# A change to a kernel

A Trainium2 kernel in raw Bass. Each change is traced through the code before it is run; then its result is given, and at the end why.

## The inputs

The reference program's inputs, by name, type and shape:

~~~text
x: float32 [8, 256, 512]
cond_2048: float32 [8, 512]
L0_cond_Wq: float32 [256, 256]
L0_cond_Wk: float32 [256, 256]
L0_cond_Wv: float32 [256, 256]
L0_cond_b: float32 [1]
L0_ffn_gate_W_packed: int32 [4096, 256]
L0_ffn_gate_scales: float32 [4096, 16]
L0_ffn_up_W_packed: int32 [4096, 256]
L0_ffn_up_scales: float32 [4096, 16]
L0_ffn_down_W_packed: int32 [512, 2048]
L0_ffn_down_scales: float32 [512, 128]
~~~

## The kernel

This version passes the check below.

~~~python
from contextlib import ExitStack
import concourse.bass as bass
import numpy as np
from concourse import mybir
P = 128
B, C, T = 8, 256, 512
F = 4096
NHEAD, DH = 16, 16
CK = C // P
TT = T // P
BLOCK = 32
QUADS = NHEAD // 4
UNIT_HEADS = P // DH
HALF = 64
SLOTS = NHEAD // 2
SEED_ROW = 48
MAX_ROW = 51
STACK_ROWS = 53
SEED_Q = 1024.0
MASK_K = 32768.0
MAX_K = 16.0
SCORE_SCALE = DH ** -0.5
Y_SCALE = 64.0
W_SCALE = 64.0
I_SCALE = 64.0
CODE_SCALE = 2.0 ** 14
UNITS = F // P
GROUP = 4
CHUNKS = B * C // 512
STEPS = CHUNKS * UNITS
RING = 2 * GROUP
IN_RING = GROUP + 1
AHEAD_UNITS = 3
LAST_CHUNK = (CHUNKS - 1) * UNITS
LAST_SHARED = LAST_CHUNK // GROUP - 1
SOLO = 2
WORDS = 2 * P + 2 * P + 256
DQ_STEPS = 5
STACK_DMAS = 10
MAX_DMAS = 4
def build(nc, x, mask, bias, wq, wk, wv, packed, scales, out):
    f32, f16, u32 = mybir.dt.float32, mybir.dt.float16, mybir.dt.uint32
    ALU, ACT, AX = mybir.AluOpType, mybir.ActivationFunctionType, mybir.AxisListType
    ctx = ExitStack()
    with ctx:
        def sb(name, shape, dt):
            return ctx.enter_context(nc.sbuf_tensor(name, shape, dt))
        def ps(name, shape, dt):
            return ctx.enter_context(nc.psum_tensor(name, shape, dt))
        def sem(name):
            return ctx.enter_context(nc.semaphore(name))
        y_hi = sb("y_hi", [P, TT, 4 * C], f16)
        y_lo = sb("y_lo", [P, TT, 4 * C], f16)
        w_ring = sb("w_ring", [P, RING, 2, 2, WORDS], f16)
        dq_packed = sb("dq_packed", [P, 2, WORDS // 2], u32)
        dq_scales = sb("dq_scales", [P, 2, WORDS], f32)
        dq_code = sb("dq_code", [P, 2, WORDS // 2], u32)
        dq_sign = sb("dq_sign", [P, 2, WORDS // 2], u32)
        dq_w = sb("dq_w", [P, 2, WORDS], f32)
        w_dram = nc.dram_tensor("w_parts", [UNITS, P, 2, 2, WORDS], f16, kind="Internal").ap()
        big = sb("big", [P, 8192], f32)
        p_exp = big[:, :].rearrange("p (k e i q) -> p k e i q", k=TT, e=2, i=2)
        acc = sb("acc", [P, 4, T], f32)
        stack = NHEAD * T
        wide = sb("wide", [P, 3 * stack], f16)
        q_stack = wide[:, 0:stack].rearrange("p (b s q) -> p b s q", b=2, q=T)
        k_stack = wide[:, stack:2 * stack].rearrange("p (b s q) -> p b s q", b=2, q=T)
        v_words = TT * NHEAD * 32
        v_rows = wide[:, 2 * stack:2 * stack + 2 * v_words].bitcast(f32).rearrange(
            "p (k h d) -> p k h d", k=TT, h=NHEAD)
        parts = wide[:, 2 * stack + 2 * v_words:].rearrange("p (u n q) -> p u n q", u=2, q=T)
        qk = [[[parts[:, u, 2 * s + i, :] for i in range(2)] for u in range(2)] for s in range(2)]
        small = sb("small", [P, 2560], f32)
        x_in = small[:, 0:1024].rearrange("p (k t) -> p k t", k=CK)
        w_parts = [[small[:, 1024 + i * 512:1024 + (i + 1) * 512].bitcast(f16).rearrange(
            "p (e k o) -> p e k o", e=2, k=CK)[:, e] for e in range(2)] for i in range(3)]
        gelu = sb("gelu", [P, 2, T], f32)
        inter = sb("inter", [P, T], f32)
        av_sb = sb("av_sb", [P, T], f32)
        y_f = sb("y_f", [P, TT, 64], f32)
        y_rec = sb("y_rec", [P, TT, 4], f32)
        maxima = sb("maxima", [P, 2, 16], f32)
        max_rows = [sb("max_hi", [16, P], f16), sb("max_lo", [16, P], f16)]
        ident = sb("ident", [P, P], f32)
        any_key = sb("any_key", [P, B], f32)
        any_now = sb("any_now", [P, 1], f32)
        in_hi = sb("in_hi", [P, IN_RING, T], f16)
        in_lo = sb("in_lo", [P, IN_RING, T], f16)
        x_parts = [sb("x_hi", [P, 2, T], f16), sb("x_lo", [P, 2, T], f16)]
        w_proj = [big[:, 6400 + i * 512:6400 + (i + 1) * 512].rearrange("p (k o) -> p k o", k=CK) for i in range(3)]
        mask_all = big[:, 0:B * T]
        mask_b = big[0:B, 4096:4608]
        mask_s = big[0:B, 4608:5120]
        any_b = big[0:B, 5120:5121]
        bias_b = big[0:B, 5121:5122]
        bias_s = big[0:B, 5122:5123]
        bias_hi = big[0:B, 5124:5125].bitcast(f16)[:, 0:1]
        bias_lo = big[0:B, 5125:5126]
        seed = big[0:B, 5632:5632 + 768].bitcast(f16).rearrange("b (r t) -> b r t", r=3)
        seed_dram = nc.dram_tensor("seed_rows", [B, 3, T], f16, kind="Internal").ap()
        qk_dram = nc.dram_tensor("qk_parts", [2, 4, DH, UNIT_HEADS, T], f16, kind="Internal").ap()
        psum = ps("psum", [P, 8, 512], f32)
        p_score, p_max, p_av, p_misc = psum[:, 0:4, :], psum[:, 4:6, :], psum[:, 6, :], psum[:, 7, :]
        def gate_bank(u):
            return psum[:, 0 if u > LAST_CHUNK and u % 2 else 2, :]
        def up_bank(u):
            return psum[:, 1 if u > LAST_CHUNK and u % 2 else 3, :]
        def out_bank(j, r):
            return psum[:, 2 + r % 2 if j < LAST_SHARED else 4 + r, :]
        proj_in = [sem(f"proj_in{i}") for i in range(3)]
        ident_in = sem("ident_in")
        mask_in = sem("mask_in")
        masks_in = sem("masks_in")
        seed_in = sem("seed_in")
        setup = sem("setup")
        fixed = sem("fixed")
        dve_own = sem("dve_own")
        any_set = sem("any_set")
        seed_out = sem("seed_out")
        x_loaded = sem("x_loaded")
        x_hi_s = sem("x_hi_s")
        x_lo_s = sem("x_lo_s")
        wp_hi_s = sem("wp_hi_s")
        wp_lo_s = sem("wp_lo_s")
        qk_proj = sem("qk_proj")
        qk_hi = sem("qk_hi")
        qk_lo = sem("qk_lo")
        v_proj = sem("v_proj")
        v_ready = sem("v_ready")
        qk_out = [sem("qk_out0"), sem("qk_out1")]
        stack_in = [sem("stack_in0"), sem("stack_in1")]
        max_mm = sem("max_mm")
        max_red = sem("max_red")
        max_t = sem("max_t")
        max_hi_s = sem("max_hi_s")
        max_lo_s = sem("max_lo_s")
        max_in = sem("max_in")
        score_mm = sem("score_mm")
        exp_done = sem("exp_done")
        av_done = sem("av_done")
        av_out = sem("av_out")
        y_t = sem("y_t")
        y_rec_s = sem("y_rec_s")
        y_norm = sem("y_norm")
        y_hi_s = sem("y_hi_s")
        y_lo_s = sem("y_lo_s")
        dq_in = [sem("dq_in0"), sem("dq_in1")]
        dq_step = sem("dq_step")
        w_f_s = sem("w_f_s")
        w_hi_s = sem("w_hi_s")
        w_lo_s = sem("w_lo_s")
        acc_in = sem("acc_in")
        w_out = [sem(f"w_out{i}") for i in range(RING)]
        w_in = [sem(f"w_in{i}") for i in range(RING)]
        gate_mm = sem("gate_mm")
        up_mm = sem("up_mm")
        gelu_s = sem("gelu_s")
        inter_s = sem("inter_s")
        in_hi_s = sem("in_hi_s")
        in_lo_s = sem("in_lo_s")
        sum_mm = sem("sum_mm")
        acc_add = sem("acc_add")
        stored = sem("stored")
        act_spare = nc.scalar.alloc_register("act_spare")
        pool_spare = nc.gpsimd.alloc_register("pool_spare")
        block = ctx.enter_context(nc.Block())
        AHEAD = 10
        PLAN = (
            "F1 A2 m A3 m AO m S00 S01 V1a m m S10 V1b V1h m S11 m Y S20 MT MH XH YN m m ML S21 MV A0 m m A1 m "
            "S30 m S31 m Q0a m Q0b m Q0h Q0l",
            "X A2 m S00 m d0 K0a K0b m K0h S01 m S10 m A3 K0l AO m m S11 Y m MT MH ML S20 MV m S21 m Q1a YN m Q1b "
            "Q1h m S30 Q1l A0 m m A1 m S31 m",
            "S00 K1a m S01 m K1b K1h m S10 m F0 K1l S11 m A2 m d1 A3 MT AO m MH m S20 ML Y m S21 MV m V0a YN m "
            "S30 m S31 A0 m m A1 m m",
            "S00 m S01 d2 m A2 m m V0b S10 V0h m m A3 m AO S11 m MT m S20 m Y YN MH m ML U G1 S21 MV m S30 A0 m S31 m "
            "A1 m wh m wl",
        )
        SHARED_PLAN = (
            "S00 m m | A2 V1a | S01 m m | A3 V1b | V1h AO S10 m m | | S11 m m | MT Y MH XH ML YN | S20 m m | A0 MV | "
            "S21 m m | Q0a | S30 m m | A1 Q0b | Q0h S31 m m Q0l | |",
            "X S00 m m | A2 K0a | S01 m m | A3 K0b | K0h AO S10 m m K0l | | S11 m m | MT Y MH ML YN | S20 m m | A0 MV | "
            "S21 m m | Q1a | S30 m m | A1 Q1b | Q1h S31 m m Q1l | |",
            "S00 m m | A2 K1a | S01 m m | A3 K1b | K1h AO S10 m m K1l F0 | | S11 m m | MT Y MH ML YN | S20 m m | A0 MV | "
            "S21 m m | V0a | S30 m m | A1 | S31 m m | |",
            "S00 m m | A2 V0b | V0h S01 m m | A3 | AO S10 m m | | S11 m m | MT Y MH ML YN | S20 m m | A0 MV | S21 m m | | "
            "G1 S30 m m | A1 | S31 m m | |",
        )
        WORK = ("Q0", "K0", "Q1", "K1", "V0", "V1")
        def plan(g, first, last, shared):
            tile = AHEAD + sum(steps.split().count("m") for steps in PLAN[:g])
            for step in (SHARED_PLAN if shared else PLAN)[g].split():
                if step in ("A2", "A3", "AO", "Y", "YN") and first and g == 0:
                    continue
                if step in ("MT", "MH", "ML", "MV") and last and g == QUADS - 1:
                    continue
                if step == "F1" and not first:
                    continue
                if last and (step in ("X", "XH", "F0", "G1") or step[0:2] in WORK and step[0:2] != "V1"):
                    continue
                if step == "m":
                    quad, at = 1 + tile // 16, tile % 16
                    tile += 1
                    if not (last and quad >= QUADS):
                        yield step, (quad, at)
                else:
                    yield step, None
        def of_batch(b, g):
            return (b, g) if g < 4 else (b + 1, g - 4)
        def of_side(side, g):
            return side if g < 4 else 1 - side
        def head_of(g, e, i):
            return 8 * (g // 2) + 4 * e + 2 * (g % 2) + i
        def attention():
            for b in range(B):
                yield b, 0, "any", None
                for g in range(QUADS):
                    for step, arg in plan(g, b == 0, b == B - 1, b >= SOLO):
                        yield b, g, step, arg
            for step in "| A2 | A3 | AO | | Y | YN".split():
                yield B, 0, step, None
        def ffn(c):
            for u in range(UNITS * c, UNITS * (c + 1)):
                for step in ("G0", "G1", "G2", "G3", "U0", "U1", "U2", "U3"):
                    yield u, step, None
                if u >= GROUP and u % GROUP == 0:
                    for r in range(4):
                        for i in range(GROUP):
                            yield u, "D", (u // GROUP - 1, r, i)
            if c == CHUNKS - 1:
                for step in ("G0", "G1"):
                    yield STEPS, step, None
                for r in range(4):
                    for i in range(GROUP):
                        yield STEPS, "D", (STEPS // GROUP - 1, r, i)
        def schedule():
            steps = list(attention())
            ready = [n + 1 for n, (b, g, step, _) in enumerate(steps) if step == "YN" and g == 0 and b >= 2 and b % 2 == 0]
            for b, g, step, arg in steps[:ready[0]]:
                yield "attention", b, g, step, arg
            for c in range(CHUNKS):
                rest = list(ffn(c))
                span = steps[ready[c]:ready[c + 1]] if c < CHUNKS - 1 else []
                left = sum(step == "|" for _, _, step, _ in span)
                for b, g, step, arg in span:
                    yield "attention", b, g, step, arg
                    if step == "|":
                        count = len(rest) // left
                        left -= 1
                        for u, name, part in rest[:count]:
                            yield "ffn", u, None, name, part
                        rest = rest[count:]
                for u, name, part in rest:
                    yield "ffn", u, None, name, part
        def wait_from(eng, sem, value):
            if not isinstance(value, int) or value > 0:
                eng.wait_ge(sem, value)
        def wait_apart(eng, spare, sem, value):
            eng.wait_ge(sem, value)
            eng.reg_mov(spare, 0)
        def group_free(eng, n):
            wait_from(eng, sum_mm, 4 * (n // GROUP - 1))
        def pair(value):
            return float(np.array([value, value], np.float16).view(np.float32)[0])
        def load_x(sp, b):
            sp.dma_start(x_in, x[b].rearrange("(k p) t -> p k t", p=P)).then_inc(x_loaded, 16)
        def load_unit(sp, n):
            wait_from(sp, w_f_s, n - 1)
            sp.dma_start(dq_packed[:, n % 2], packed[n]).then_inc(dq_in[n % 2], 16)
            sp.dma_start(dq_scales[:, n % 2],
                         scales[n].unsqueeze(1).broadcast_to([8, 16, WORDS])).then_inc(dq_in[n % 2], 16)
        def spill_unit(sp, n):
            sp.wait_ge(w_lo_s, n + 1)
            sp.dma_start(w_dram[n], w_ring[:, n % RING]).then_inc(w_out[n % RING], 16)
        def reload_unit(sp, n):
            group_free(sp, n)
            if n < UNITS + RING:
                sp.wait_ge(w_out[n % RING], 16 * (UNITS // RING))
            sp.dma_start(w_ring[:, n % RING], w_dram[n % UNITS]).then_inc(w_in[n % RING], 16)
        def store_rows(sp, c):
            for r in range(4):
                sp.wait_ge(acc_add, 4 * ((c + 1) * UNITS // GROUP - 1) + r + 1)
                sp.dma_start(out[(4 * c + r) * P:(4 * c + r + 1) * P, :], acc[:, r, :]).then_inc(stored, 16)
        def load_rows(sp, c):
            wait_from(sp, stored, 64 * c)
            sp.dma_start(acc[:, :, :], x.rearrange("b (k p) t -> p (b k) t", p=P)[:, 4 * c:4 * c + 4, :]).then_inc(acc_in, 16)
        def store_qk(sp, b, u, side):
            sp.wait_ge(qk_lo, 4 * b + 2 * u + side + 1)
            for n in (2 * side, 2 * side + 1):
                sp.dma_start(qk_dram[u, n].rearrange("r h q -> h r q"), parts[:, u, n]).then_inc(qk_out[u], 16)
        def fill_stack(sp, b, side, u, again):
            sp.wait_ge(qk_out[u], 64 * b + 64)
            if again:
                sp.wait_ge(score_mm, 32 * (b - 2) + 16 * u + 16)
            slots = slice(4 * u, 4 * u + 4)
            for e in range(2):
                r, heads = HALF * e, slice(4 * e, 4 * e + 4)
                sp.dma_start(q_stack[r:r + 32, side, slots, :],
                             qk_dram[u, 0:1, :, heads].broadcast_to([2, DH, 4, T])).then_inc(stack_in[u], 16)
                sp.dma_start(q_stack[r + 32:r + 48, side, slots, :], qk_dram[u, 1, :, heads]).then_inc(stack_in[u], 16)
                sp.dma_start(k_stack[r:r + 32, side, slots, :], qk_dram[u, 2:4, :, heads]).then_inc(stack_in[u], 16)
                sp.dma_start(k_stack[r + 32:r + 48, side, slots, :], qk_dram[u, 2, :, heads]).then_inc(stack_in[u], 16)
                sp.dma_start(k_stack[r + SEED_ROW:r + SEED_ROW + 3, side, slots, :],
                             seed_dram[b].unsqueeze(1).broadcast_to([3, 4, T])).then_inc(stack_in[u], 16)
        def move_max(sp, b, side, g):
            sp.wait_ge(max_lo_s, 4 * b + g + 1)
            for e in range(2):
                for i in range(2):
                    r = HALF * e + MAX_ROW + i
                    sp.dma_start(q_stack[r:r + 1, side, 2 * g:2 * g + 2, :].rearrange(
                        "o h (t q) -> o (h t) q", q=P), max_rows[i][8 * e:8 * e + 8, :]).then_inc(max_in, 16)
        def weight_f(pool, n):
            pool.wait_ge(dq_step, DQ_STEPS * n + DQ_STEPS)
            wait_from(pool, w_lo_s, n)
            nc.gpsimd.tensor_tensor(dq_w[:, :, :], dq_code[:, :, :].bitcast(f16),
                                    dq_scales[:, n % 2].unsqueeze(1).broadcast_to([P, 2, WORDS]),
                                    ALU.mult).then_inc(w_f_s, 1)
        def weight_hi(act, n):
            if n >= RING:
                group_free(act, n)
                act.wait_ge(w_out[n % RING], 16 * (n // RING))
            act.wait_ge(w_f_s, n + 1)
            nc.scalar.activation(w_ring[:, n % RING, 0], dq_w[:, :, :], ACT.Copy,
                                 scale=CODE_SCALE * W_SCALE).then_inc(w_hi_s, 1)
        def weight_lo(dve, n):
            dve.wait_ge(w_hi_s, n + 1)
            nc.vector.scalar_tensor_tensor(out=w_ring[:, n % RING, 1], in0=dq_w[:, :, :], scalar=CODE_SCALE * W_SCALE,
                                           in1=w_ring[:, n % RING, 0], op0=ALU.mult,
                                           op1=ALU.subtract).then_inc(w_lo_s, 1)
        def decode(dve, n, k):
            done, raw = DQ_STEPS * n, dq_packed[:, n % 2]
            if k == 0:
                dve.wait_ge(dq_in[n % 2], 32 * (n // 2) + 32)
                wait_from(dve, w_f_s, n)
            if k < 2:
                nc.vector.tensor_scalar(dq_code[:, k], raw, 9 - 4 * k, 0x0E000E00, ALU.logical_shift_left,
                                        ALU.bitwise_and).then_inc(dq_step, 1)
                nc.vector.tensor_scalar(dq_sign[:, k], raw, 12 - 4 * k, 0x80008000, ALU.logical_shift_left,
                                        ALU.bitwise_and).then_inc(dq_step, 1)
            else:
                dve.wait_ge(dq_step, done + 4)
                nc.vector.tensor_tensor(dq_code[:, :, :], dq_sign[:, :, :], dq_code[:, :, :],
                                        ALU.bitwise_or).then_inc(dq_step, 1)
        @block.sync
        def _(sp):
            load_x(sp, 0)
            for i, w in enumerate((wq, wk, wv)):
                sp.dma_start(w_proj[i], w.rearrange("(k p) o -> p k o", p=P)).then_inc(proj_in[i], 16)
            load_unit(sp, 0)
            load_unit(sp, 1)
            sp.wait_ge(setup, 4)
            sp.wait_ge(fixed, 2)
            sp.dma_start(seed_dram, seed).then_inc(seed_out, 16)
            store_qk(sp, 0, 0, 0)
            store_qk(sp, 0, 0, 1)
            sp.wait_ge(x_lo_s, 1)
            sp.wait_ge(v_proj, 1)
            load_x(sp, 1)
            sp.wait_ge(seed_out, 16)
            fill_stack(sp, 0, 0, 0, False)
            move_max(sp, 0, 0, 0)
            load_rows(sp, 0)
            for kind, b, g, step, arg in schedule():
                if kind == "ffn":
                    u, c = b, b // UNITS
                    if step == "G0" and u < STEPS:
                        if u + AHEAD_UNITS + 1 < UNITS:
                            load_unit(sp, u + AHEAD_UNITS + 1)
                        if UNITS <= u + AHEAD_UNITS + 1 < STEPS:
                            reload_unit(sp, u + AHEAD_UNITS + 1)
                    elif step == "U2" and u + AHEAD_UNITS - 1 < UNITS:
                        for n in range(0 if u == 0 else u + AHEAD_UNITS - 1, u + AHEAD_UNITS):
                            spill_unit(sp, n)
                    elif step == "U0" and c and u % UNITS == 1:
                        store_rows(sp, c - 1)
                    elif step == "G2" and c and u % UNITS == 2:
                        load_rows(sp, c)
                elif step == "X":
                    if b + 2 < B:
                        sp.wait_ge(x_lo_s, b + 2)
                        load_x(sp, b + 2)
                elif step[0:2] in WORK and step[0] != "V" and step[2] == "l":
                    store_qk(sp, b + 1, int(step[1]), "QK".index(step[0]))
                elif step == "F0":
                    fill_stack(sp, b + 1, 1 - b % 2, 0, b > 0)
                elif step == "F1":
                    fill_stack(sp, b, b % 2, 1, False)
                elif step == "G1":
                    fill_stack(sp, b + 1, 1 - b % 2, 1, b > 0)
                elif step == "U" and b < SOLO:
                    load_unit(sp, b + 2)
            store_rows(sp, CHUNKS - 1)
            sp.wait_ge(stored, 64 * CHUNKS)
        @block.gpsimd
        def _(pool):
            for e in range(2):
                nc.gpsimd.memset(k_stack[HALF * e + 32:HALF * e + 64].bitcast(f32), pair(MAX_K)).then_inc(fixed, 1)
                pool.wait_ge(fixed, e + 1)
            nc.gpsimd.memset(v_rows[:, :, :, :], 0.0).then_inc(fixed, 1)
            pool.wait_ge(fixed, 3)
            nc.gpsimd.memset(v_rows[:, :, :, DH:DH + 1], 1.0 / Y_SCALE).then_inc(fixed, 1)
            pool.wait_ge(fixed, 4)
            nc.gpsimd.memset(ident[:, :], 0.0).then_inc(ident_in, 1)
            pool.wait_ge(ident_in, 1)
            nc.gpsimd.affine_select(out=ident[:, :], in_=ident[:, :], compare_op=ALU.not_equal, fill=1.0, base=0,
                                    pattern=[[-1, P]], channel_multiplier=1).then_inc(ident_in, 1)
            def split_y(b, g):
                q = 4 * b + g
                hi, lo = (y[:, :, b % 4 * C + g // 2 * P:b % 4 * C + g // 2 * P + P].rearrange(
                    "p t (e l c) -> p t e l c", e=2, l=2)[:, :, :, g % 2, :] for y in (y_hi, y_lo))
                f = y_f[:, :, :].rearrange("p t (e c) -> p t e c", e=2)
                if b >= 4:
                    pool.wait_ge(up_mm, UNITS * (b // 2 - 1))
                wait_apart(pool, pool_spare, y_norm, q + 1)
                nc.gpsimd.tensor_copy(hi, f).then_inc(y_hi_s, 1)
                wait_apart(pool, pool_spare, y_hi_s, q + 1)
                nc.gpsimd.tensor_tensor(lo, f, hi, ALU.subtract).then_inc(y_lo_s, 1)
            def x_low(b):
                pool.wait_ge(x_hi_s, b + 1)
                nc.gpsimd.tensor_tensor(x_parts[1][:, :, :], x_in, x_parts[0][:, :, :],
                                        ALU.subtract).then_inc(x_lo_s, 1)
            x_low(0)
            weight_f(pool, 0)
            def inter_low(u):
                wait_apart(pool, pool_spare, in_hi_s, u + 1)
                nc.gpsimd.tensor_tensor(in_lo[:, u % IN_RING, :], inter[:, :], in_hi[:, u % IN_RING, :],
                                        ALU.subtract).then_inc(in_lo_s, 1)
            for kind, b, g, step, arg in schedule():
                if kind == "ffn":
                    u = b
                    if step == "G1" and u:
                        inter_low(u - 1)
                    elif step == "U0" and u + AHEAD_UNITS < UNITS:
                        weight_f(pool, u + AHEAD_UNITS)
                elif step == "YN":
                    split_y(*((b, g - 1) if g else (b - 1, 3)))
                elif step == "XH":
                    x_low(b + 1)
                elif step == "d2" and b < SOLO:
                    weight_f(pool, b + 1)
        @block.scalar
        def _(act):
            def qk_part(b, side, u, first, bank):
                n = 4 * b + 2 * u + side
                if not first:
                    act.wait_ge(qk_out[u], 64 * b)
                    if side == 0 and u == 0:
                        act.wait_ge(any_set, b + 1)
                act.wait_ge(qk_proj, n + 1)
                scale = (1.0 if first else 1.0 / W_SCALE) if side else any_now[:, :]
                nc.scalar.activation(qk[side][u][0], bank, ACT.Copy, scale=scale).then_inc(qk_hi, 1)
            def v_part(b, u, first, scale):
                act.wait_ge(v_proj, 2 * b + u + 1)
                if not first:
                    act.wait_ge(av_done, 16 * (b - 1) + 8 * u + 8)
                nc.scalar.activation(v_rows[:, :, u * UNIT_HEADS:(u + 1) * UNIT_HEADS, 0:DH],
                                     p_misc.rearrange("p (k h d) -> p k h d", k=TT, h=UNIT_HEADS),
                                     ACT.Copy, scale=scale).then_inc(v_ready, 1)
            def x_high(b):
                act.wait_ge(x_loaded, 16 * b + 16)
                wait_from(act, v_proj, 2 * b)
                nc.scalar.copy(x_parts[0][:, :, :], x_in).then_inc(x_hi_s, 1)
            def max_part(b, g, first):
                q = 4 * b + g
                act.wait_ge(max_t, q + 1)
                if not (first and g == 0):
                    act.wait_ge(max_in, 16 * MAX_DMAS * q)
                nc.scalar.activation(max_rows[0][:, :], p_misc[0:16, 0:P], ACT.Copy,
                                     scale=-1.0 / MAX_K).then_inc(max_hi_s, 1)
            act.dma_start(mask_all[:, 0:T], mask[0].partition_broadcast(P)).then_inc(mask_in, 16)
            act.dma_start(mask_b, mask).then_inc(seed_in, 16)
            act.dma_start(bias_b, bias.partition_broadcast(B)).then_inc(seed_in, 16)
            act.dma_start(mask_all[:, T:],
                          mask[1:].rearrange("b t -> (b t)").partition_broadcast(P)).then_inc(masks_in, 16)
            act.wait_ge(any_set, 1)
            for u in range(2):
                for side in range(2):
                    qk_part(0, side, u, True, psum[:, 2 * u + side, :])
            act.wait_ge(fixed, 4)
            v_part(0, 0, True, 1.0)
            x_high(0)
            for i in range(3):
                act.wait_ge(proj_in[i], 16)
                nc.scalar.activation(w_parts[i][0], w_proj[i], ACT.Copy, scale=W_SCALE).then_inc(wp_hi_s, 1)
            store_qk(act, 0, 1, 0)
            store_qk(act, 0, 1, 1)
            weight_hi(act, 0)
            max_part(0, 0, True)
            def copy_av(q):
                act.wait_ge(av_done, 4 * q + 4)
                wait_from(act, y_t, q)
                nc.scalar.copy(av_sb[:, :], p_av).then_inc(av_out, 1)
            def gelu_part(u):
                act.wait_ge(gate_mm, u + 1)
                wait_from(act, inter_s, u - 1)
                nc.scalar.activation(gelu[:, u % 2, :], gate_bank(u), ACT.Gelu_apprx_tanh,
                                     scale=1.0 / (Y_SCALE * W_SCALE)).then_inc(gelu_s, 1)
            def inter_high(u):
                act.wait_ge(inter_s, u + 1)
                if u >= IN_RING:
                    act.wait_ge(sum_mm, 4 * ((u - IN_RING) // GROUP + 1))
                nc.scalar.copy(in_hi[:, u % IN_RING, :], inter[:, :]).then_inc(in_hi_s, 1)
            for kind, b, g, step, arg in schedule():
                if kind == "ffn":
                    u = b
                    if step == "G0" and u:
                        inter_high(u - 1)
                    elif step == "G1" and SOLO < u + AHEAD_UNITS - 1 < UNITS:
                        weight_hi(act, u + AHEAD_UNITS - 1)
                    elif step == "G3":
                        gelu_part(u)
                    continue
                q, first = 4 * b + g, b == 0
                if step[0] == "S":
                    k, i = int(step[1]), int(step[2])
                    bank = 2 * i if b < SOLO else 0
                    act.wait_ge(score_mm, 8 * q + 2 * k + i + 1)
                    wait_from(act, av_done, 4 * q - 3 + k)
                    nc.scalar.activation(p_exp[:, k, :, i], p_score[:, bank:bank + 2, :], ACT.Exp,
                                         scale=SCORE_SCALE).then_inc(exp_done, 1)
                elif step == "AO":
                    copy_av(q - 1)
                elif step == "MH":
                    max_part(*of_batch(b, g + 1), False)
                elif step == "MV":
                    nb, ng = of_batch(b, g + 1)
                    move_max(act, nb, of_side(b % 2, g + 1), ng)
                elif step[0:2] in WORK and step[2] == "h":
                    u = int(step[1])
                    if step[0] == "V":
                        v_part(b + 1 - u, u, first and u == 1, 1.0 / W_SCALE)
                    else:
                        qk_part(b + 1, "QK".index(step[0]), u, False, p_misc)
                elif step == "XH":
                    x_high(b + 1)
                elif step == "wh" and b < SOLO:
                    weight_hi(act, b + 1)
        @block.vector
        def _(dve):
            for e in range(2):
                nc.vector.memset(q_stack[HALF * e + 32:HALF * e + 64].bitcast(f32), pair(SEED_Q)).then_inc(setup, 1)
            dve.wait_ge(mask_in, 16)
            nc.vector.reduce_max(any_now[:, :], mask_all[:, 0:T], AX.X).then_inc(any_set, 1)
            dve.wait_ge(seed_in, 32)
            nc.vector.reduce_max(any_b, mask_b, AX.X).then_inc(dve_own, 1)
            nc.vector.tensor_scalar(mask_s, mask_b, 1.0, MASK_K, ALU.subtract, ALU.mult).then_inc(dve_own, 1)
            nc.vector.tensor_scalar(bias_s, bias_b, 1.0 / (SCORE_SCALE * SEED_Q), None, ALU.mult).then_inc(dve_own, 1)
            dve.wait_ge(dve_own, 3)
            nc.vector.tensor_scalar(seed[:, 0, :], mask_s, any_b, None, ALU.mult).then_inc(dve_own, 1)
            nc.vector.tensor_scalar(bias_s, bias_s, any_b, None, ALU.mult).then_inc(dve_own, 1)
            dve.wait_ge(dve_own, 5)
            nc.vector.tensor_copy(bias_hi, bias_s).then_inc(dve_own, 1)
            dve.wait_ge(dve_own, 6)
            nc.vector.tensor_tensor(bias_lo, bias_s, bias_hi, ALU.subtract).then_inc(dve_own, 1)
            nc.vector.tensor_scalar(mask_s, mask_b, 0.0, None, ALU.mult).then_inc(dve_own, 1)
            dve.wait_ge(dve_own, 8)
            nc.vector.tensor_scalar(seed[:, 1, :], mask_s, bias_hi, None, ALU.add).then_inc(setup, 1)
            nc.vector.tensor_scalar(seed[:, 2, :], mask_s, bias_lo, None, ALU.add).then_inc(setup, 1)
            def qk_part(b, side, u, bank, first):
                n = 4 * b + 2 * u + side
                dve.wait_ge(qk_hi, n + 1)
                scale = (1.0 if first else 1.0 / W_SCALE) if side else any_now[:, :]
                nc.vector.scalar_tensor_tensor(out=qk[side][u][1], in0=bank, scalar=scale, in1=qk[side][u][0],
                                               op0=ALU.mult, op1=ALU.subtract).then_inc(qk_lo, 1)
            def reduce_maximum(b, g, n):
                q = 4 * b + g
                if n == 0:
                    wait_from(dve, max_t, q - 1)
                dve.wait_ge(max_mm, 16 * q + n + 1)
                column = 8 * (n % 2) + n // 2
                nc.vector.reduce_max(maxima[:, g % 2, column:column + 1], p_max[:, n % 2, :], AX.X).then_inc(max_red, 1)
            def reduce_pair(b, g, n):
                q = 4 * b + g
                if n == 0:
                    wait_from(dve, max_t, q - 1)
                dve.wait_ge(max_mm, 16 * q + n + 2)
                nc.vector.reduce_max(maxima[:, g % 2, n // 2:n // 2 + 9:8], p_max, AX.X).then_inc(max_red, 2)
            def max_part(b, g):
                q = 4 * b + g
                dve.wait_ge(max_hi_s, q + 1)
                nc.vector.scalar_tensor_tensor(out=max_rows[1][:, :], in0=p_misc[0:16, 0:P], scalar=-1.0 / MAX_K,
                                               in1=max_rows[0][:, :], op0=ALU.mult,
                                               op1=ALU.subtract).then_inc(max_lo_s, 1)
            def normalise(q):
                dve.wait_ge(y_t, q + 1)
                nc.vector.reciprocal(y_rec[:, :, :], y_rows[:, :, :, DH]).then_inc(y_rec_s, 1)
                dve.wait_ge(y_rec_s, q + 1)
                wait_from(dve, y_lo_s, q)
                nc.vector.tensor_tensor(y_f[:, :, :].rearrange("p k (h d) -> p k h d", h=4), y_rows[:, :, :, 0:DH],
                                        y_rec[:, :, :].unsqueeze(3).broadcast_to([P, TT, 4, DH]),
                                        ALU.mult).then_inc(y_norm, 1)
            y_rows = p_av.rearrange("p (k h d) -> p k h d", k=TT, h=4)
            for side, u in ((0, 0), (1, 0), (0, 1), (1, 1)):
                qk_part(0, side, u, psum[:, 2 * u + side, :], True)
            dve.wait_ge(masks_in, 16)
            nc.vector.reduce_max(any_key[:, :], mask_all.rearrange("p (b t) -> p b t", b=B),
                                 AX.X).then_inc(dve_own, 1)
            for i in range(3):
                dve.wait_ge(wp_hi_s, i + 1)
                nc.vector.scalar_tensor_tensor(out=w_parts[i][1], in0=w_proj[i], scalar=W_SCALE, in1=w_parts[i][0],
                                               op0=ALU.mult, op1=ALU.subtract).then_inc(wp_lo_s, 1)
            dve.wait_ge(dve_own, 9)
            nc.vector.tensor_scalar(any_key[:, :], any_key[:, :], 1.0 / W_SCALE, None, ALU.mult).then_inc(dve_own, 1)
            dve.wait_ge(dve_own, 10)
            for k in range(3):
                decode(dve, 0, k)
            for n in range(8):
                reduce_maximum(0, 0, n)
            weight_lo(dve, 0)
            for n in range(8, 16):
                reduce_maximum(0, 0, n)
            max_part(0, 0)
            for n in range(AHEAD):
                reduce_maximum(0, 1, n)
            def inter_part(u):
                dve.wait_ge(gelu_s, u + 1)
                dve.wait_ge(up_mm, u + 1)
                wait_from(dve, in_lo_s, u)
                nc.vector.scalar_tensor_tensor(out=inter[:, :], in0=up_bank(u),
                                               scalar=I_SCALE / (Y_SCALE * W_SCALE),
                                               in1=gelu[:, u % 2, :], op0=ALU.mult, op1=ALU.mult).then_inc(inter_s, 1)
            def add_rows(j, r):
                dve.wait_ge(sum_mm, 4 * j + r + 1)
                if j % (UNITS // GROUP) == 0:
                    dve.wait_ge(acc_in, 16 * (j // (UNITS // GROUP)) + 16)
                else:
                    dve.wait_ge(acc_add, 4 * (j - 1) + r + 1)
                nc.vector.scalar_tensor_tensor(out=acc[:, r, :], in0=out_bank(j, r), scalar=1.0 / (I_SCALE * W_SCALE),
                                               in1=acc[:, r, :], op0=ALU.mult, op1=ALU.add).then_inc(acc_add, 1)
            for kind, b, g, step, arg in schedule():
                if kind == "ffn":
                    u, n = b, b + AHEAD_UNITS
                    if step[0] == "G" and step[1] in "012" and n < UNITS:
                        decode(dve, n, int(step[1]))
                    elif step == "G3" and SOLO < n - 1 < UNITS:
                        weight_lo(dve, n - 1)
                    elif step == "U3":
                        inter_part(u)
                    elif step == "D" and arg[2] == GROUP - 1:
                        add_rows(arg[0], arg[1])
                elif step == "any":
                    if b < B - 1:
                        nc.vector.tensor_copy(any_now[:, :], any_key[:, b + 1:b + 2]).then_inc(any_set, 1)
                elif step == "m":
                    if b < SOLO:
                        reduce_maximum(*of_batch(b, arg[0]), arg[1])
                    elif arg[1] % 2:
                        reduce_pair(*of_batch(b, arg[0]), arg[1] - 1)
                elif step == "ML":
                    max_part(*of_batch(b, g + 1))
                elif step == "YN":
                    normalise(4 * b + g - 1)
                elif step[0:2] in WORK and step[2] == "l":
                    qk_part(b + 1, "QK".index(step[0]), int(step[1]), p_misc, False)
                elif step[0] == "d" and b < SOLO:
                    decode(dve, b + 1, int(step[1]))
                elif step == "wl" and b < SOLO:
                    weight_lo(dve, b + 1)
        @block.tensor
        def _(pe):
            def first_qk(side, u, bank):
                for k in range(CK):
                    last = nc.tensor.matmul(bank, w_proj[side][:, k, u * P:(u + 1) * P], x_in[:, k, :],
                                            start=(k == 0), stop=(k == CK - 1))
                last.then_inc(qk_proj, 1)
            def first_v():
                for t in range(TT):
                    for k in range(CK):
                        last = nc.tensor.matmul(p_misc[:, t * P:(t + 1) * P], x_in[:, k, t * P:(t + 1) * P],
                                                w_proj[2][:, k, 0:P], start=(k == 0), stop=(k == CK - 1))
                last.then_inc(v_proj, 1)
            def project_qk(side, u, k):
                for n, (i, j) in enumerate(((0, 0), (0, 1), (1, 0))):
                    last = nc.tensor.matmul(p_misc, w_parts[side][i][:, k, u * P:(u + 1) * P], x_parts[j][:, k, :],
                                            start=(k == 0 and n == 0), stop=(k == CK - 1 and n == 2))
                if k == CK - 1:
                    last.then_inc(qk_proj, 1)
            def project_v(u, i):
                for t in (2 * i, 2 * i + 1):
                    for k in range(CK):
                        for n, (a, c) in enumerate(((0, 0), (0, 1), (1, 0))):
                            last = nc.tensor.matmul(p_misc[:, t * P:(t + 1) * P], x_parts[a][:, k, t * P:(t + 1) * P],
                                                    w_parts[2][c][:, k, u * P:(u + 1) * P],
                                                    start=(k == 0 and n == 0), stop=(k == CK - 1 and n == 2))
                if i == 1:
                    last.then_inc(v_proj, 1)
            def max_tile(b, side, g, n, b_now):
                if n == 0:
                    pe.wait_ge(stack_in[g // 2], 16 * STACK_DMAS * b + 16 * STACK_DMAS)
                if b_now < SOLO or n % 2 == 0:
                    wait_from(pe, max_red, 16 * (4 * b + g) + n - (1 if b_now < SOLO else 0))
                e, i, t = n % 2, n // 8, n // 2 % 4
                rows, s = slice(HALF * e, HALF * e + MAX_ROW), 2 * g + i
                nc.tensor.matmul(p_max[:, n % 2, :], q_stack[rows, side, s, t * P:(t + 1) * P],
                                 k_stack[rows, side, s, :], start=True, stop=True).then_inc(max_mm, 1)
            def transpose_maxima(b, g):
                pe.wait_ge(max_red, 16 * (4 * b + g) + 16)
                nc.tensor.transpose(p_misc[0:16, 0:P], maxima[:, g % 2, :], ident[:, :]).then_inc(max_t, 1)
            def scores(b, side, g, k, i):
                n = 8 * (4 * b + g) + 2 * k + i
                if k == 0 and i == 0:
                    pe.wait_ge(max_in, 16 * MAX_DMAS * (4 * b + g) + 16 * MAX_DMAS)
                wait_from(pe, exp_done, n - 1 if b < SOLO else n)
                bank = 2 * i if b < SOLO else 0
                for e in range(2):
                    rows, s = slice(HALF * e, HALF * e + STACK_ROWS), 2 * g + i
                    last = nc.tensor.matmul(p_score[:, bank + e, :], k_stack[rows, side, s, k * P:(k + 1) * P],
                                            q_stack[rows, side, s, :], start=True, stop=True)
                last.then_inc(score_mm, 1)
            def product_v(b, g, k):
                q = 4 * b + g
                pe.wait_ge(exp_done, 8 * q + 2 * k + 2)
                if k == 0:
                    pe.wait_ge(v_ready, 2 * b + g // 2 + 1)
                    wait_from(pe, y_norm, q)
                for e in range(2):
                    for i in range(2):
                        r = 64 * e + 32 * i
                        last = nc.tensor.matmul(p_av[r:r + 32, :], v_rows[:, k, head_of(g, e, i), :],
                                                p_exp[:, k, e, i, :], start=(k == 0), stop=(k == TT - 1))
                last.then_inc(av_done, 1)
            def transpose_y(q):
                pe.wait_ge(av_out, q + 1)
                for t in range(TT):
                    last = nc.tensor.transpose(p_av[:, t * P:(t + 1) * P], av_sb[:, t * P:(t + 1) * P], ident[:, :])
                last.then_inc(y_t, 1)
            pe.wait_ge(x_loaded, 16)
            for u in range(2):
                for side in range(2):
                    pe.wait_ge(proj_in[side], 16)
                    first_qk(side, u, psum[:, 2 * u + side, :])
            pe.wait_ge(proj_in[2], 16)
            first_v()
            for n in range(16):
                max_tile(0, 0, 0, n, 0)
            pe.wait_ge(v_ready, 1)
            pe.wait_ge(ident_in, 2)
            transpose_maxima(0, 0)
            for n in range(AHEAD):
                max_tile(0, 0, 1, n, 0)
            def three_products(dst, u, cols, k):
                w, c = w_ring[:, u % RING], u // UNITS % 2
                cols = slice(cols + k // 2 * P, cols + k // 2 * P + P)
                hi, lo = (y[:, k, 512 * c:512 * c + 512] for y in (y_hi, y_lo))
                nc.tensor.matmul(dst, w[:, 0, k % 2, cols], hi, start=(k == 0), stop=False)
                nc.tensor.matmul(dst, w[:, 0, k % 2, cols], lo, start=False, stop=False)
                return nc.tensor.matmul(dst, w[:, 1, k % 2, cols], hi, start=False, stop=(k == TT - 1))
            def wait_bank(u, used, freed):
                if u > LAST_CHUNK:
                    wait_from(pe, freed, u - 1)
                elif u > GROUP and u % GROUP == 1:
                    pe.wait_ge(acc_add, 4 * (u // GROUP - 1) + used + 3)
                else:
                    wait_from(pe, freed, u)
            def gate(u, k):
                if k == 0:
                    if u % UNITS == 0:
                        pe.wait_ge(y_lo_s, 8 * (u // UNITS) + 8)
                    if u < UNITS:
                        pe.wait_ge(w_lo_s, u + 1)
                    else:
                        pe.wait_ge(w_in[u % RING], 16 * (u // RING - UNITS // RING) + 16)
                    wait_bank(u, 0, gelu_s)
                last = three_products(gate_bank(u), u, 0, k)
                if k == TT - 1:
                    last.then_inc(gate_mm, 1)
            def up(u, k):
                if k == 0:
                    wait_bank(u, 1, inter_s)
                last = three_products(up_bank(u), u, 2 * P, k)
                if k == TT - 1:
                    last.then_inc(up_mm, 1)
            def down(j, r, i):
                u = GROUP * j + i
                if i == 0:
                    if r == 0:
                        pe.wait_ge(in_lo_s, GROUP * j + GROUP)
                    if j > LAST_SHARED:
                        pe.wait_ge(acc_add, 4 * (j - 1) + r + 1)
                    elif j < LAST_SHARED:
                        if r < 2:
                            pe.wait_ge((gelu_s, inter_s)[r], GROUP * j + GROUP + 1)
                        else:
                            pe.wait_ge(acc_add, 4 * j + r - 1)
                slot = u % RING - u % 2
                w_hi, w_lo = (w_ring[:, slot:slot + 2, p, u % 2, 4 * P:4 * P + 256] for p in range(2))
                dst, rows, s = out_bank(j, r), slice(r * P, (r + 1) * P), u % IN_RING
                nc.tensor.matmul(dst, in_hi[:, s, rows], w_hi, start=(i == 0), stop=False)
                nc.tensor.matmul(dst, in_hi[:, s, rows], w_lo, start=False, stop=False)
                last = nc.tensor.matmul(dst, in_lo[:, s, rows], w_hi, start=False, stop=(i == GROUP - 1))
                if i == GROUP - 1:
                    last.then_inc(sum_mm, 1)
            misc = None
            for kind, b, g, step, arg in schedule():
                if kind == "ffn":
                    if step == "D":
                        down(*arg)
                    elif b < STEPS:
                        (gate if step[0] == "G" else up)(b, int(step[1]))
                    continue
                q, side = 4 * b + g, b % 2
                if step == "any":
                    misc = (max_lo_s, q + 1)
                elif step[0] == "S":
                    scores(b, side, g, int(step[1]), int(step[2]))
                elif step == "m":
                    nb, ng = of_batch(b, arg[0])
                    if b < SOLO:
                        max_tile(nb, of_side(side, arg[0]), ng, arg[1], b)
                    elif arg[1] % 2:
                        for n in (arg[1] - 1, arg[1]):
                            max_tile(nb, of_side(side, arg[0]), ng, n, b)
                elif step in ("A2", "A3"):
                    product_v(*((b, g - 1) if g else (b - 1, 3)), int(step[1]))
                elif step in ("A0", "A1"):
                    product_v(b, g, int(step[1]))
                elif step == "Y":
                    transpose_y(q - 1)
                elif step == "MT":
                    pe.wait_ge(*misc)
                    transpose_maxima(*of_batch(b, g + 1))
                    misc = (max_lo_s, q + 2)
                elif step[0:2] in WORK and step[2] in "ab":
                    u, piece = int(step[1]), "ab".index(step[2])
                    if piece == 0:
                        pe.wait_ge(*misc)
                    if step == "V1a":
                        pe.wait_ge(wp_lo_s, 3)
                        pe.wait_ge(x_lo_s, b + 1)
                    if step == "Q0a":
                        pe.wait_ge(x_lo_s, b + 2)
                    if step[0] == "V":
                        project_v(u, piece)
                        misc = (v_ready, 2 * (b + 1 - u) + u + 1)
                    else:
                        part = "QK".index(step[0])
                        project_qk(part, u, piece)
                        misc = (qk_lo, 4 * (b + 1) + 2 * u + part + 1)
def by_parity(a, axis):
    shape = a.shape
    a = a.reshape(*shape[:axis], shape[axis] // 256, 128, 2, *shape[axis + 1:])
    return a.swapaxes(axis + 1, axis + 2).reshape(shape)
def kernel(**inputs):
    import concourse.bacc as bacc
    import numpy as np
    from concourse.bass_utils import run_bass_kernel_spmd
    given = {k: np.asarray(v) for k, v in inputs.items()}
    def ffn_units(gate, up, down):
        r = gate.shape[0] // 2
        g, u = (a.reshape(2, r, F // P, P).transpose(2, 1, 0, 3).reshape(F // P, r, 2 * P) for a in (gate, up))
        d = down.reshape(F // 256, r, 2, 256).transpose(0, 2, 1, 3).reshape(F // P, r, 256)
        return np.ascontiguousarray(np.concatenate([g, u, d], axis=2))
    gate_w, up_w = (by_parity(given[f"L0_ffn_{n}_W_packed"], 0).T for n in ("gate", "up"))
    gate_s, up_s = (by_parity(given[f"L0_ffn_{n}_scales"], 0).T for n in ("gate", "up"))
    down_w, down_s = (by_parity(given[f"L0_ffn_down_{n}"], 0).T for n in ("W_packed", "scales"))
    arrays = {
        "x": by_parity(given["x"], 2),
        "mask": by_parity(given["cond_2048"], 1),
        "bias": given["L0_cond_b"],
        "wq": given["L0_cond_Wq"].T,
        "wk": given["L0_cond_Wk"].T,
        "wv": given["L0_cond_Wv"].T,
        "packed": np.ascontiguousarray(ffn_units(gate_w, up_w, down_w).view(np.uint16)[:, :, ::2]).view(np.uint32),
        "scales": ffn_units(gate_s, up_s, down_s),
    }
    arrays = {k: np.ascontiguousarray(v) for k, v in arrays.items()}
    nc = bacc.Bacc("TRN2", target_bir_lowering=False, num_devices=1)
    args = {k: nc.dram_tensor(k, v.shape, mybir.dt.from_np(v.dtype), kind="ExternalInput").ap()
            for k, v in arrays.items()}
    out = nc.dram_tensor("out", (B * C, T), mybir.dt.float32, kind="ExternalOutput").ap()
    build(nc, out=out, **args)
    r = run_bass_kernel_spmd(nc, [arrays], core_ids=[0])
    got = r.results[0]["out"].reshape(B, C, T // 256, 2, 128)
    return np.ascontiguousarray(got.swapaxes(3, 4)).reshape(B, C, T)
~~~

## The check

Each version is built for the chip and then run in the instruction-level simulator with its race detector on. The run must end, and the outputs must be finite and agree with the reference within bounds. A version can fail by a data race, a semaphore race, a deadlock, NaN or inf, wrong values, a read of memory that it has not written, or a refusal by the build. The simulator fills memory that was never written with NaN and refuses most reads of bytes that still belong to an earlier tile.

## Change 1, to the kernel above

~~~diff
--- before.py
+++ after.py
@@ -175,20 +175,10 @@
             "S00 m S01 d2 m A2 m m V0b S10 V0h m m A3 m AO S11 m MT m S20 m Y YN MH m ML U G1 S21 MV m S30 A0 m S31 m "
             "A1 m wh m wl",
         )
-        SHARED_PLAN = (
-            "S00 m m | A2 V1a | S01 m m | A3 V1b | V1h AO S10 m m | | S11 m m | MT Y MH XH ML YN | S20 m m | A0 MV | "
-            "S21 m m | Q0a | S30 m m | A1 Q0b | Q0h S31 m m Q0l | |",
-            "X S00 m m | A2 K0a | S01 m m | A3 K0b | K0h AO S10 m m K0l | | S11 m m | MT Y MH ML YN | S20 m m | A0 MV | "
-            "S21 m m | Q1a | S30 m m | A1 Q1b | Q1h S31 m m Q1l | |",
-            "S00 m m | A2 K1a | S01 m m | A3 K1b | K1h AO S10 m m K1l F0 | | S11 m m | MT Y MH ML YN | S20 m m | A0 MV | "
-            "S21 m m | V0a | S30 m m | A1 | S31 m m | |",
-            "S00 m m | A2 V0b | V0h S01 m m | A3 | AO S10 m m | | S11 m m | MT Y MH ML YN | S20 m m | A0 MV | S21 m m | | "
-            "G1 S30 m m | A1 | S31 m m | |",
-        )
         WORK = ("Q0", "K0", "Q1", "K1", "V0", "V1")
-        def plan(g, first, last, shared):
+        def plan(g, first, last):
             tile = AHEAD + sum(steps.split().count("m") for steps in PLAN[:g])
-            for step in (SHARED_PLAN if shared else PLAN)[g].split():
+            for step in PLAN[g].split():
                 if step in ("A2", "A3", "AO", "Y", "YN") and first and g == 0:
                     continue
                 if step in ("MT", "MH", "ML", "MV") and last and g == QUADS - 1:
@@ -214,9 +204,9 @@
             for b in range(B):
                 yield b, 0, "any", None
                 for g in range(QUADS):
-                    for step, arg in plan(g, b == 0, b == B - 1, b >= SOLO):
+                    for step, arg in plan(g, b == 0, b == B - 1):
                         yield b, g, step, arg
-            for step in "| A2 | A3 | AO | | Y | YN".split():
+            for step in ("A2", "A3", "AO", "Y", "YN"):
                 yield B, 0, step, None
         def ffn(c):
             for u in range(UNITS * c, UNITS * (c + 1)):
@@ -232,6 +222,8 @@
                 for r in range(4):
                     for i in range(GROUP):
                         yield STEPS, "D", (STEPS // GROUP - 1, r, i)
+        def on_pe(step):
+            return step[0] in "SmAY" and step not in ("AO", "YN") or step == "MT" or step[0:2] in WORK and step[2] in "ab"
         def schedule():
             steps = list(attention())
             ready = [n + 1 for n, (b, g, step, _) in enumerate(steps) if step == "YN" and g == 0 and b >= 2 and b % 2 == 0]
@@ -240,10 +232,10 @@
             for c in range(CHUNKS):
                 rest = list(ffn(c))
                 span = steps[ready[c]:ready[c + 1]] if c < CHUNKS - 1 else []
-                left = sum(step == "|" for _, _, step, _ in span)
+                left = sum(on_pe(step) for _, _, step, _ in span)
                 for b, g, step, arg in span:
                     yield "attention", b, g, step, arg
-                    if step == "|":
+                    if on_pe(step):
                         count = len(rest) // left
                         left -= 1
                         for u, name, part in rest[:count]:
~~~

### Trace

1. Hunks in order.
 - `SHARED_PLAN` is removed. `plan` loses `shared`, so batches 2 to 7 walk `PLAN`.
 - `attention()` calls `plan` with three arguments, and its tail is A2, A3, AO, Y, YN without bars.
 - `on_pe` is added.
 - `schedule()` counts and places FFN pieces after `on_pe` steps instead of "|".
 - No buffer, bank function, semaphore or engine body is edited. Touched through order: banks 0-1 (scores), 2-3 (FFN), 4-5 (maxima), 6 (AV), 7 (misc).

2. Python level. `plan` has one caller, and it passes three arguments. `on_pe` groups as (first letter in "SmAY", and not AO/YN) or MT or a WORK a/b piece. "any" starts with a lowercase a, so it is false. `step[2]` is evaluated only when the two-letter prefix is in `WORK`, and those steps have three letters. `left` equals the number of true steps in the span, so `len(rest) // left` never divides by zero and the last one empties `rest`. Chunk 0 has 256 + 7*16 = 368 pieces over roughly 270 places, so one or two per place.

3. Does `ready` still have four entries? `PLAN[0]` holds one YN, and it is skipped only for b = 0. With b = 2, 4, 6 and the tail's b = 8, there are four. Chunk c starts after the YN of b = 2c+2, which is `split_y(b-1, 3)`, giving `y_lo_s` = 4b = 8c+8. That is what `gate` waits for.

4. Solo-only steps now occur in batches 2 to 7. "U", "d2", "d*", "wh" and "wl" all carry `b < SOLO` in their engine branches. F1 is skipped by `step == "F1" and not first`. For b = 7, X, XH, F0, G1 and all WORK but V1 are dropped. No decode or load repeats.

5. Maximum tiles in pairs. For b >= 2 only odd `arg[1]` emits, as (n-1, n). Each quad of `PLAN` has 16 m, so quad g starts at tile 10+16g, which is even, and no pair straddles plans. Batch 1 ends at tile 73, i.e. tiles 0..9 of (2, 1). Batch 2 starts at 10, skips it, and at 11 emits 10 and 11. PE waits `max_red >= 16q+10`, which the single reductions have met. The pair reduction adds 2 after `max_mm >= 16q+12`.

6. Can MT come before its quad is complete? Tile 15 is the sixth m of each plan. The m before MT number 7 in `PLAN[0]`, 8 in `PLAN[1]`, 6 in `PLAN[2]` and 8 in `PLAN[3]`. In `PLAN[2]` the sixth m emits pair 14/15 directly before A3 and MT, so `max_red` reaches 16(q+1)+16 from an earlier step. Reuse of `maxima[:, g % 2]` at n = 0 waits `max_t >= q-1`, and that MT sits in the preceding plan.

7. Scores have one bank pair now that these plans run with `bank = 0`. PE waits `exp_done >= n`. The exp for k waits `av_done >= 4q-3+k`: S0/S1 need A0/A1 of the previous quad, which come in that quad, and S2/S3 need its A2/A3. In every plan A2 and A3 precede S20. `PLAN[2]` runs S00, S01, S10, S11 before A2, and the exp of S11 needs only 4q-2, which A1 supplied. A3 needs `exp_done >= 8q`, given by the prior S31. No cycle.

8. Does FFN meet scores of batch 1 in banks 2-3? FFN starts after YN in batch 2, quad 0. PE has by then passed S00 with `exp_done >= 64`, so every read from batch 1 is finished.

9. AV bank. AO (`av_done >= 4q`) precedes Y (`av_out`), Y precedes YN (`y_t`), and YN precedes A0, which waits `y_norm >= q`. In `PLAN[1]` YN comes after Q1a but before A0; `PLAN[2]` and `PLAN[3]` also have it before A0. The tail's Y may be followed by FFN pieces before YN, but no such piece uses bank 6 before u = 96, which waits `y_lo_s >= 32`.

10. Misc bank. The order is V1a V1b V1h, MT MH ML, Q0 / K0, MT, Q1 / K1, MT, V0a / V0b V0h, MT. PE waits `misc` before each first piece, with the value of the last reader. At "any" the pair (`max_lo_s`, 4b+1) equals what the last MT left, 4b-1+2. The V0 result, filled across two plans, shares bank 7 with nothing, because no MT stands between V0a and V0b and FFN lies in 2-3.

11. x buffers. XH waits `v_proj >= 2(b+1)`, and V1b is before it. Q0a waits `x_lo_s >= b+2`, and XH is before that. X is issued in quad 1 and waits `x_lo_s >= b+2`, so `x_in` is free. `any_now` is rewritten at "any" after DVE finished Q1l of the prior batch, which followed the ACT read through `qk_hi`.

12. Stacks and DRAM parts. F0 comes in `PLAN[2]` before K1l and needs, of the two `qk_out`, only `qk_out[0]`, complete after K0l. Its first use is quad index 4, the eighth m of the same plan, later than F0. The eighth m of `PLAN[3]` is quad index 5, (b+1, 1), which uses `stack_in[0]` too, so G1 standing after it does no harm. G1 needs K1l, stored in quad 2; its use is the eighth m of the next `PLAN[0]`. Overwriting `qk_dram[1]` at Q1l of quad 1 follows PE's wait on `stack_in[1]` in quad 0. `score_mm >= 32(b-1)+16u+16` protects the old side; the move of maxima rows follows that through `stack_in`, `max_mm`, `max_red`, `max_t`.

13. Could finer mixing close a cycle across engines? All engines walk one schedule. FFN waits name earlier FFN pieces: SP at G0 waits `w_f_s >= u+3`, given at U0 of u-1; the spill at U2 waits `w_lo_s >= u+3`, given at G3 of u. FFN order is unchanged. `split_y` with b = 4 waits `up_mm >= 32`, and its YN is in batch 4 quad 1, after chunk 0 is drained; b = 6 waits 64 likewise.

14. Accumulation bits. The Trainium skill's PSUM page says a group's first matmul clears the bits of its bank and quadrants. Gate and up groups now interleave singly with attention matmuls, but each open group has its own bank: 0/1 scores, 2/3 FFN, 4/5 maxima, 6, 7. `down` reuses 2-3 only between whole units. AV groups lie in separate 32-partition quadrants of bank 6.

15. Ranking. No fault is found. The riskiest new combination is the solo order with single-buffered scores and paired maxima; `wait_from(pe, exp_done, n)` and the sixth m before every MT close it. The forecast is that it ends with unchanged values.

Verdict before the run: it passes the check (chance of passing: 93 in 100).

### Result

The version deadlocked.

~~~text
DeadlockException: Deadlock detected!
simulate(): machine quiescent with 11 timeline(s) still parked — deadlock:
  Core 0: SP waits for PE, PE waits for SP.
  Core 0: SP is stuck at I-451 (DMACopy, kernel.py:270): sum_mm (Sem170) is 34 and must be >= 36. PE I-9326 (Matmult, kernel.py:781) would add 1, but comes 10 instructions after I-9315, where PE is stuck; 93 more instructions would add to it.
  Core 0: PE is stuck at I-9315 (EventSemaphore, just before kernel.py:685): stack_in0 (Sem124) is 800 and must be >= 960. SP I-454 (DMACopy, kernel.py:289) would add 16, but comes 2 instructions after I-451, where SP is stuck; 29 more instructions would add to it.
  Core 0: ACT is stuck at I-2575 (EventSemaphore, just before kernel.py:510): score_mm (Sem132) is 148 and must be >= 149. PE I-9323 (Matmult, kernel.py:698) would add 1, but comes 7 instructions after I-9315, where PE is stuck; 107 more instructions would add to it.
  Core 0: PL is stuck at I-1092 (TensorCopy, kernel.py:406): y_norm (Sem138) is 17 and must be >= 18. DVE I-4924 
~~~

## Trying a fix

SP is parked in `reload_unit`; 4 * (n // GROUP - 1) = 36 gives n = 40, issued at G0 of unit 36. The missing `sum_mm` counts are rows 2 and 3 of group 8, whose D pieces follow U3 of unit 36. PE stands at `max_tile` with 160b + 160 = 960, so b = 5, needing the F0 fill queued behind SP's reload. The schedule thus has G0, F0, that tile, then the last D. Step 13 omitted this forward wait; placing pieces after `on_pe` steps lets F0 and its tile fall inside the window. The message is cut in the Pool line. SP must not wait for a later piece: one unit later, group n // GROUP - 2 is already issued. This cures every group, whereas moving F0 cures one alignment.

~~~diff
--- before.py
+++ after.py
@@ -358,6 +358,6 @@
                         if u + AHEAD_UNITS + 1 < UNITS:
                             load_unit(sp, u + AHEAD_UNITS + 1)
-                        if UNITS <= u + AHEAD_UNITS + 1 < STEPS:
-                            reload_unit(sp, u + AHEAD_UNITS + 1)
+                        if UNITS <= u + AHEAD_UNITS < STEPS:
+                            reload_unit(sp, u + AHEAD_UNITS)
                     elif step == "U2" and u + AHEAD_UNITS - 1 < UNITS:
                         for n in range(0 if u == 0 else u + AHEAD_UNITS - 1, u + AHEAD_UNITS):
~~~

Unit 40 is now reloaded at G0 of unit 37, after all D pieces of group 8, and still precedes its gate by three units. Units 32 to 127 are each reloaded once, from u = 29 to 124; the spills behind `w_out` stay earlier or on time, since unit 31 is spilled at U2 of 29 and reloaded over at n = 39. Other waits recounted point backwards. The remaining risk is a race in the finer mixing that the deadlock hid. Chance of passing: 90 in 100.

The patched version passed the check.

The run ended with passing values, so the deadlock is gone and no race behind it was found; it was not run on a chip. The patch cures the fault: every reload's `group_free` wait now names earlier pieces. It gives up one unit of reload lead, and the finer mixing stays. "SP must not wait for a later piece" is too strict: the first kernel did wait so and passed.

## Why change 1 failed

A forward wait in a shared schedule is safe only while nothing another engine needs before the awaited piece sits behind it; the code decides this. Before the change, bars carried three pieces each in chunk 1: `F0` came after 87 pieces and the tile after 93, past piece 72 and before the next such reload at piece 97. The DMA page puts a DMA's semaphore wait on the issuing sequencer, so a chip would hang too (not run).

The trace in hindsight. Step 13 went wrong at "FFN waits name earlier FFN pieces". It tested `w_f_s`, the spill and `split_y`, but left out `reload_unit`. Dividing out `4 * (n // GROUP - 1)` for any u that is a multiple of 4 would have shown a wait for four sums more than the pieces before that `G0` give.

Step 12 placed `F0` before the eighth m and took that for enough; SP could not reach `F0`. Step 2 stopped at "roughly 270 places" for chunk 0 and never positioned pieces against `F0`. In chunk 1, 384 pieces over 264 places put one piece after each of the first 144. `F0` of batch 4 then comes after 59 pieces and its tile after 66, while unit 36's `G0` is piece 49 and its `D` pieces are 57 to 72. All of this is derivable from `PLAN` and `ffn`.

The numbers of steps 5 to 7 hold on a recount, but the conclusion in step 15 does not.

To carry over. When a change re-interleaves two work streams through one schedule, work out for each engine's wait whether its increment stands earlier or later in that schedule. For each forward wait, check whether anything queued behind it on the blocked engine is now needed, directly or through other engines, before the awaited increment can come.
